# A change to a kernel

A Trainium2 kernel in Tile. Each change is traced through the code before it is run; then its result is given, and at the end why.

## The inputs

From the reference program:

~~~python
kernel_name = 'mk_adj_preln_d4_adj_64_76e23d'
~~~

The reference program's inputs, by name, type and shape:

~~~text
x: float32 [16, 1024, 64]
adj: float32 [16, 1024, 1024]
nodemask: bool [16, 1024]
L0_gnn_t: float32 []
L0_gnn_W1: float32 [128, 64]
L0_gnn_b1: float32 [64]
L0_gnn_W2: float32 [64, 64]
L0_gnn_b2: float32 [64]
L0_gnn_E1: float32 [128, 64]
L0_gnn_be1: float32 [64]
L0_gnn_E2: float32 [64, 1]
L0_gnn_be2: float32 [1]
L2_gnn_W1: float32 [64, 128]
L2_gnn_b1: float32 [128]
L2_gnn_W2: float32 [128, 64]
L2_gnn_b2: float32 [64]
L3_gnn_W_neighbors: float32 [64, 64]
L3_gnn_W_self: float32 [64, 64]
L3_gnn_bias: float32 [1, 64]
~~~

## The kernel

This version passes the check below. Parts that the changes do not touch are left out, as marked.

~~~python
from contextlib import ExitStack
import concourse.bass as bass
import concourse.tile as tile
from concourse import mybir
from concourse._compat import with_exitstack
F32 = mybir.dt.float32
F16 = mybir.dt.float16
BF = mybir.dt.bfloat16
I32 = mybir.dt.int32
U16 = mybir.dt.uint16
U8 = mybir.dt.uint8
AF = mybir.ActivationFunctionType
ALU = mybir.AluOpType
AX = mybir.AxisListType
P = 128
C = 64
NB = 8
N = 1024
G = 32
L = 32
NCG = 16
NK = 6
NP = 4
T_THRESH = 10.0
F_ID, F_SW, F_ROW, F_LIDX, F_SGN, F_S2, F_RK, F_END = 0, 128, 380, 385, 386, 387, 403, 915
B_SW, B_SW2, B_LB, B_END = 0, 252, 504, 3576
H_ID, H_OFF, H_ONE, H_G, H_PI, H_END = 0, 128, 256, 384, 516, 1028
I16 = mybir.dt.int16
GROUPS = [(0, 1, 38, 17), (1, 1, 20, 15), (2, 2, 18, 12), (4, 2, 16, 10), (6, 2, 13, 1)]
E_ID, E_ONE, E_CAP, E_LOW, E_CN, E_Q, E_END = 0, 128, 256, 264, 272, 280, 320
J_ID, J_BIG, J_OFF, J_ST, J_ROW, J_ONE, J_PI, J_NI, J_END = 0, 128, 256, 384, 896, 1920, 2048, 2176, 2184
PLACES = [22, 20, 18, 17, 16, 14, 13, 12]
PACKS = [(22, 2, 64), (24, 4, 32), (28, 10, 12)]
KB = 4
def _span(cap, low):
    return (low - 1) // 4, -(-3 * (cap - 1) // 4)
def _network(cap, low):
    n = 1
    while n < cap:
# ... lines 40 to 60 left out
def _patterns(items):
# ... lines 62 to 66 left out
            def run(start, v):
                row = [start]
                while (z := (*x[:2], row[-1][2] + v[0], row[-1][3] + v[1])) in left:
                    row.append(z)
                return row
# ... lines 72 to 85 left out
    return out
def _program(cap, low):
    home, out = [0] * cap, []
    for layer in _network(cap, low):
        for greater in (True, False):
            items = [(home[i], home[j], i, j) for i, j, a, b in layer if (a if greater else b)]
            out += [(greater, p) for p in _patterns(items)]
        for i, j, _, _ in layer:
            home[i] ^= 1
            home[j] ^= 1
    lo, hi = _span(cap, low)
    return out, _patterns([(home[q], 0, q, q - lo) for q in range(lo, hi + 1)])
QT = sum((_span(cap, low)[1] + 1 - _span(cap, low)[0]) * n for _, n, cap, low in GROUPS)
@with_exitstack
def general_path(ctx: ExitStack, tc: tile.TileContext, t: dict, out: bass.AP):
    nc = tc.nc
    x_in, adj, nodemask = t["x"], t["adj"], t["nodemask"]
    B = x_in.shape[0]
    const = ctx.enter_context(tc.tile_pool(name="const", bufs=1))
    loads = ctx.enter_context(tc.tile_pool(name="loads", bufs=3))
    graph = ctx.enter_context(tc.tile_pool(name="graph", bufs=1))
    nodes = ctx.enter_context(tc.tile_pool(name="nodes", bufs=2))
    srt = ctx.enter_context(tc.tile_pool(name="srt", bufs=2))
    wpool = ctx.enter_context(tc.tile_pool(name="wpool", bufs=2))
    work = ctx.enter_context(tc.tile_pool(name="work", bufs=2))
    rows = ctx.enter_context(tc.tile_pool(name="rows", bufs=1))
    psum = ctx.enter_context(tc.tile_pool(name="psum", bufs=1, space=bass.MemoryType.PSUM))
    dram = ctx.enter_context(tc.tile_pool(name="dram", bufs=2, space=bass.MemoryType.DRAM))
    def bank(dt=F32):
        return psum.tile([P, 2048 // mybir.dt.size(dt)], dt, tag="t", name="pt", bufs=2)
    def big(shape, dt):
        return work.tile(shape, dt, tag="big", name="big", bufs=4)
    def mid(shape, dt):
        return work.tile(shape, dt, tag="mid", name="mid", bufs=4)
    cf = const.tile([P, F_END], F32, name="cf")
    nc.sync.dma_start(cf, t["cf"])
    cb = const.tile([P, B_END], BF, name="cb")
    nc.scalar.dma_start(cb, t["cb"])
    ch = const.tile([P, H_END], F16, name="ch")
    nc.scalar.dma_start(ch, t["ch"])
    identf, identh = cf[:, F_ID:F_ID + P], ch[:, H_ID:H_ID + P]
# ... lines 127 to 133 left out
    def swin(table, o):
        return table[:, 124 - o:252 - o]
    sw_f, sw_b, sw_b256 = cf[:, F_SW:F_SW + 252], cb[:, B_SW:B_SW + 252], cb[:, B_SW2:B_SW2 + 252]
    eps = const.tile([P, 1], F32, name="eps")
    nc.vector.memset(eps, 1e-5)
    def weight(name, n):
        w = const.tile([n, t[name].shape[1]], F32, name=name)
        nc.gpsimd.dma_start(w, t[name])
        return w
    def column(name, n):
        w = const.tile([n, 1], F32, name=name)
        nc.gpsimd.dma_start(w, t[name].rearrange("(n o) -> n o", o=1))
        return w
    def along(name, src):
        w = const.tile([P, C], F32, name=name)
        nc.gpsimd.dma_start(w, bass.AP(tensor=src.tensor, offset=src.offset, ap=[[0, P], [1, C]]))
        return w[:, None, :].to_broadcast([P, NB, C])
    w01, w02 = weight("L0_gnn_W1", 2 * C), weight("L0_gnn_W2", C)
    b01, b02 = column("L0_gnn_b1", C), along("b02", t["L0_gnn_b2"])
    w21, w22 = weight("L2_gnn_W1", C), weight("L2_gnn_W2", P)
    b21, b22 = column("L2_gnn_b1", P), along("b22", t["L2_gnn_b2"])
    w3n, w3s = weight("L3_gnn_W_neighbors", C), weight("L3_gnn_W_self", C)
    b3 = along("b3", t["L3_gnn_bias"])
    mask8 = const.tile([B * NB, P], U8, name="mask8")
    nc.gpsimd.dma_start(mask8, nodemask.rearrange("b (i p) -> (b i) p", p=P))
    maskf = const.tile([B * NB, P], F32, name="maskf")
# ... lines 160 to 162 left out
    mask = const.tile([P, B, NB], F32, name="mask")
    nc.vector.tensor_copy(mask.rearrange("p b i -> p (b i)"), pm[:, :B * NB])
    def preln(x):
        ha = nodes.tile([P, NB, C + 1], F32, name="ha")
        s = nodes.tile([P, 4, NB], F32, name="stat")
        xc = mid([P, NB, C], F32)
        sq = mid([P, NB, C], F32)
        nc.vector.tensor_reduce(s[:, 0], x, AX.X, ALU.add)
        nc.vector.tensor_scalar(s[:, 1], s[:, 0], 1.0 / C, None, op0=ALU.mult)
        nc.vector.tensor_tensor(xc, x, s[:, 1, :, None].to_broadcast([P, NB, C]), ALU.subtract)
        nc.scalar.activation(sq, xc, AF.Square)
        nc.vector.tensor_reduce(s[:, 2], sq, AX.X, ALU.add)
        nc.scalar.activation(s[:, 3], s[:, 2], AF.Sqrt, bias=eps, scale=1.0 / C)
        nc.vector.reciprocal(s[:, 2], s[:, 3])
        nc.vector.tensor_tensor(xc, xc, s[:, 2, :, None].to_broadcast([P, NB, C]), ALU.mult)
        nc.vector.tensor_scalar(ha[:, :, :C], xc, 0.0, None, op0=ALU.max)
        nc.gpsimd.memset(ha[:, :, C:], 1.0)
        return ha
    def transposed(h, dst):
        for q in range(2):
            p = bank()
            for u in range(4):
                nc.tensor.transpose(p[:C, u * P:(u + 1) * P], h[:, 4 * q + u, :C], identf)
            nc.scalar.copy(dst[:, q * 512:(q + 1) * 512], p[:C, :])
    def messages(h, adjt, dst, p0):
        for q in range(2):
            p = bank()
            for j in range(NB):
                nc.tensor.matmul(p[p0:p0 + C, :], h[:, j, :C], adjt[:, j, q * 512:(q + 1) * 512],
                                 start=j == 0, stop=j == NB - 1)
            nc.scalar.copy(dst[:, q * 512:(q + 1) * 512], p[p0:p0 + C, :])
    def per_node(p, lhs, w):
        for i in range(NB):
            nc.tensor.matmul(p[:, i * C:(i + 1) * C], lhs[:, i * P:(i + 1) * P], w, start=True, stop=True)
        return p.rearrange("p (i c) -> p i c", c=C)
    def load_graph(b):
        adjt = graph.tile([P, NB, N], F32, name="adjt")
        validt = graph.tile([P, NB, N], F16, name="validt")
        rems = [work.tile([P, NB // 2, N], U8, tag="cd", name="rem") for _ in range(2)]
        for i in range(NB):
            a = loads.tile([P, N], F32, name="a")
# ... lines 204 to 218 left out
            si = nodes.tile([P, 2], I32, name="si")
            nc.vector.tensor_scalar(si[:, 0:1], cum[:, N - 1:N], 1.0, None, op0=ALU.add)
            nc.vector.tensor_scalar(si[:, 1:2], si[:, 0:1], 1, None, op0=ALU.arith_shift_right)
            sf = nodes.tile([P, 4], F32, name="sf")
# ... lines 223 to 241 left out
        deg = graph.tile([P, 3, NB], F32, name="deg")
# ... lines 243 to 248 left out
        return adjt, validt, deg[:, 2]
    def layer0(x, adjt):
        ha = preln(x)
        zt = big([P, N], F32)
        transposed(ha, zt[:C])
        messages(ha, adjt, zt[C:], C)
        th = big([C, N], F32)
# ... lines 256 to 259 left out
        dh = per_node(bank(), th, w02)
        nc.vector.tensor_tensor(x, x, b02, ALU.add)
        nc.vector.tensor_tensor(x, x, dh, ALU.add)
    def layer1(x, adjt):
        ha = preln(x)
        den = nodes.tile([P, NB], F32, name="den")
# ... lines 266 to 285 left out
    def network(key, pay):
        def exchange(a, b, lo, hi, pa, pb, plo, phi, shape):
# ... lines 288 to 292 left out
            m = srt.tile([P, 512], F16, name="sm", bufs=1)
            d = srt.tile([P, 512], F16, name="sd", bufs=1)
# ... lines 295 to 303 left out
        def fresh():
            return (srt.tile([P, 512], F32, name="sk"),
                    None if pay is None else srt.tile([P, 512], F16, name="sp"))
        def step(size, mirror):
            nonlocal key, pay
            h = size // 2
            k2, p2 = fresh()
            def halves(v):
                if v is None:
                    return None, None
                v = v.rearrange("p (u v) -> p u v", v=size)
                return v[:, :, :h], (v[:, :, size - 1:h - 1:-1] if mirror else v[:, :, h:])
            (a, b), (lo, hi), (pa, pb), (plo, phi) = map(halves, (key, k2, pay, p2))
            exchange(a, b, lo, hi, pa, pb, plo, phi, (512 // size, h))
            key, pay = k2, p2
# ... lines 319 to 343 left out
    def rank_nodes(ha):
        key = srt.tile([P, 512], F32, name="sk")
# ... lines 346 to 360 left out
        scratch = dram.tile([G, C, L], F32, name="scratch")
# ... lines 362 to 364 left out
        split = srt.tile([P, 3, NCG, L], BF, name="split", bufs=1)
# ... lines 366 to 369 left out
        key = srt.tile([P, 512], F32, name="sk")
# ... lines 371 to 385 left out
        buk = srt.tile([P, NB, NCG, 4], F16, name="buk", bufs=1)
        bits = srt.tile([P, NP, NB, NCG, 4], F16, name="bits", bufs=1)
# ... lines 388 to 398 left out
    def positions(validt):
        kb = rows.tile([P, NK, N], F16, name="kb")
        kr = rows.tile([P, 512], F16, name="kr")
        coef = rows.tile([P, 512], F32, name="coef")
# ... lines 403 to 422 left out
    def bucket_weights(cg, buk, bits):
        bk = buk[:, :, cg, None, :]
        oh = wpool.tile([P, NB, G + 1, 4], BF, name="oh")
        nc.vector.tensor_tensor(oh, bk.to_broadcast([P, NB, G + 1, 4]),
                                iota_g[:, None].to_broadcast([P, NB, G + 1, 4]), ALU.is_equal)
        below = wpool.tile([P, NB, G, 4], BF, name="below")
        nc.vector.tensor_tensor(below, bk.to_broadcast([P, NB, G, 4]),
                                iota_g[:, None, 1:].to_broadcast([P, NB, G, 4]), ALU.is_lt)
        edge = wpool.tile([P, NB, G, 4], BF, name="edge", bufs=1)
        nc.vector.tensor_tensor(edge, oh[:, :, 1:], oh[:, :, :G], ALU.subtract)
        pieces = [wpool.tile([P, NB, G, 4], BF, name="piece", bufs=5) for _ in range(NP)]
# ... lines 434 to 438 left out
    def ts(o, a, s0, op0, s1=None, op1=None):
        if op1 is None:
            nc.vector.tensor_scalar(o, a, s0, None, op0=op0)
        else:
            nc.vector.tensor_scalar(o, a, s0, s1, op0=op0, op1=op1)
    SHR, AND = ALU.logical_shift_right, ALU.bitwise_and
    def bit_counts(w):
        c1, c2, c4, u = (rows.tile([P, 512], U16, name=n) for n in ("c1", "c2", "c4", "tmp"))
        tt = nc.vector.tensor_tensor
        ts(u, w, 1, SHR, 0x5555, AND)
        tt(c1, w, u, ALU.subtract)
        ts(u, c1, 2, SHR, 0x3333, AND)
        ts(c2, c1, 0x3333, AND)
        tt(c2, c2, u, ALU.add)
        ts(u, c2, 4, SHR)
        tt(c4, c2, u, ALU.add)
        ts(c4, c4, 0x0F0F, AND)
        return c1, c2, c4, u
    def select_bit(w0, w1, r):
        tt = nc.vector.tensor_tensor
        m, s, v = (rows.tile([P, 512], U16, name=n) for n in ("m", "s", "v"))
        def descend(n, first=False):
            tt(m, r, v, ALU.is_ge)
            tt(v, v, m, ALU.mult)
            tt(r, r, v, ALU.subtract)
            if first:
                ts(s, m, float(n), ALU.mult)
            else:
                ts(v, m, float(n), ALU.mult)
                tt(s, s, v, ALU.add)
# ... lines 469 to 475 left out
        top = rows.tile([P, 512], U16, name="top")
# ... lines 477 to 485 left out
        place = rows.tile([P, 512], BF, name="place", bufs=2)
        tt(place, s, top, ALU.add)
        return place
    def quantiles(ha, validt, split, buk, bits, kb, kr, coef):
        res = nodes.tile([P, NB, C], F32, name="res", bufs=1)
        for cgp in range(NCG // 2):
            acc = [psum.tile([P, 512], F32, name=n) for n in ("cu", "h0", "h1")]
            below_k = []
            for tl in range(4):
# ... lines 495 to 497 left out
                cd = work.tile([P, 2 + NP, 512], F16, name="cd")
                for i, w in enumerate(weights):
                    p = psum.tile([P, 512], F32, name="pg", bufs=2)
# ... lines 501 to 508 left out
                for k in range(NK):
                    pr = work.tile([P, 1 + NP, 512], BF, name="pr")
# ... lines 511 to 518 left out
            w0, w1, r = (rows.tile([P, 512], U16, name=n) for n in ("w0", "w1", "r"))
# ... lines 520 to 523 left out
            val = psum.tile([P, 512], F32, name="val")
            for tl in range(4):
                g, h = divmod(tl, 2)
                cg = 2 * cgp + g
                if h == 0:
                    tab = work.tile([P, 3, L, 4], BF, name="tab")
# ... lines 530 to 553 left out
            def part(v, h):
                v = v[:, 4 * h:4 * h + 4, :C].rearrange("p f (c g) -> p f g c", g=NCG)
                return v[:, :, 2 * cgp:2 * cgp + 2, :]
# ... lines 557 to 559 left out
    def layer2(b, x, validt):
        ha = preln(x)
        split, buk, bits = rank_nodes(ha)
        res = quantiles(ha, validt, split, buk, bits, *positions(validt))
        rt = big([P, N], F32)
        transposed(res, rt[:C])
        h1 = big([P, N], F32)
# ... lines 567 to 574 left out
        nc.vector.tensor_tensor(x, x, o[:, 0], ALU.add)
    def layer3(x, adjt, inv_deg):
        ha = preln(x)
        ht = big([P, N], F32)
        transposed(ha, ht[:C])
        mt = big([C, N], F32)
        messages(ha, adjt, mt, 0)
        o = big([P, 2, NB, C], F32)
        zn = per_node(bank(), mt, w3n)
        nc.vector.tensor_tensor(o[:, 0], zn, inv_deg[:, :, None].to_broadcast([P, NB, C]), ALU.mult)
        zs = per_node(bank(), ht[:C], w3s)
# ... lines 586 to 588 left out
    for b in range(B):
        x = nodes.tile([P, NB, C], F32, name="x")
        nc.gpsimd.dma_start(x, x_in[b].rearrange("(i p) c -> p i c", p=P))
        adjt, validt, inv_deg = load_graph(b)
# ... lines 593 to 598 left out
def direct_path(ctx: ExitStack, tc: tile.TileContext, t: dict, out: bass.AP, flag):
    nc = tc.nc
    x_in, adj, nodemask = t["x"], t["adj"], t["nodemask"]
    B = x_in.shape[0]
    const = ctx.enter_context(tc.tile_pool(name="const", bufs=1))
    loads = ctx.enter_context(tc.tile_pool(name="loads", bufs=2))
    graph = ctx.enter_context(tc.tile_pool(name="graph", bufs=1))
    nodes = ctx.enter_context(tc.tile_pool(name="nodes", bufs=2))
    lists = ctx.enter_context(tc.tile_pool(name="lists", bufs=2))
    work = ctx.enter_context(tc.tile_pool(name="work", bufs=2))
    raws = ctx.enter_context(tc.tile_pool(name="raws", bufs=1))
    psum = ctx.enter_context(tc.tile_pool(name="psum", bufs=1, space=bass.MemoryType.PSUM))
    dram = ctx.enter_context(tc.tile_pool(name="dram", bufs=2, space=bass.MemoryType.DRAM))
    tt, ts, act = nc.vector.tensor_tensor, nc.vector.tensor_scalar, nc.scalar.activation
    cf = const.tile([P, E_END], F32, name="ef")
    nc.sync.dma_start(cf, t["ef"])
    ch = const.tile([P, J_END], F16, name="eh")
    nc.scalar.dma_start(ch, t["eh"])
    identf, onesf = cf[:, E_ID:E_ID + P], cf[:, E_ONE:E_ONE + P]
# ... lines 618 to 622 left out
    eps = const.tile([P, 1], F32, name="eps")
    nc.vector.memset(eps, 1e-5)
    zero = const.tile([1, C], F32, name="zero")
    nc.vector.memset(zero, 0.0)
    bad = const.tile([P, NB], F32, name="bad")
    nc.vector.memset(bad, 0.0)
    def weight(name, n):
        w = const.tile([n, t[name].shape[1]], F32, name=name)
        nc.gpsimd.dma_start(w, t[name])
        return w
    def column(name, n):
        w = const.tile([n, 1], F32, name=name)
        nc.gpsimd.dma_start(w, t[name].rearrange("(n o) -> n o", o=1))
        return w
    def along(name, src):
        w = const.tile([P, C], F32, name=name)
        nc.gpsimd.dma_start(w, bass.AP(tensor=src.tensor, offset=src.offset, ap=[[0, P], [1, C]]))
        return w[:, None, :].to_broadcast([P, NB, C])
    w01, w02 = weight("L0_gnn_W1", 2 * C), weight("L0_gnn_W2", C)
    b01, b02 = column("L0_gnn_b1", C), along("b02", t["L0_gnn_b2"])
    w21, w22 = weight("L2_gnn_W1", C), weight("L2_gnn_W2", P)
    b21, b22 = column("L2_gnn_b1", P), along("b22", t["L2_gnn_b2"])
    w3n, w3s = weight("L3_gnn_W_neighbors", C), weight("L3_gnn_W_self", C)
    b3 = along("b3", t["L3_gnn_bias"])
    mask8 = lists.tile([B * NB, P], U8, tag="ab", name="mask8")
    nc.gpsimd.dma_start(mask8, nodemask.rearrange("b (i p) -> (b i) p", p=P))
    maskf = lists.tile([B * NB, P], F32, tag="ab", name="maskf")
    nc.vector.tensor_copy(maskf, mask8)
    pm = psum.tile([P, 512], F32, tag="t", name="pt", bufs=3)
    nc.tensor.transpose(pm[:, :B * NB], maskf, identf[:B * NB, :B * NB])
    mask = const.tile([P, B, NB], F32, name="mask")
# ... lines 654 to 656 left out
    clk = Clock()
    def after(dve=0.0, pe=0.0, act=0.0, lat=0.3):
        clk.dve += dve
        at = clk.dve
        if pe:
            clk.pe = at = max(clk.pe, at) + pe
        if act:
            clk.act = at = max(clk.act, at) + act
        return at + lat
    def bank(dt=F32):
        return psum.tile([P, 2048 // mybir.dt.size(dt)], dt, tag="t", name="pt", bufs=3)
    def bank2():
        return psum.tile([P, N], F32, tag="t2", name="pt2", bufs=2)
    def big(u, shape):
        return work.tile(shape, F32, tag=f"big{u}", name="big", bufs=2)
    def mid(u, shape):
        return work.tile(shape, F32, tag=f"mid{u}", name="mid", bufs=2)
    def preln(u, x, ha):
        s = nodes.tile([P, 4, NB], F32, name="stat")
        xc = mid(u, [P, NB, C])
        sq = mid(u, [P, NB, C])
        nc.vector.tensor_reduce(s[:, 0], x, AX.X, ALU.add)
        ts(s[:, 1], s[:, 0], 1.0 / C, None, op0=ALU.mult)
        tt(xc, x, s[:, 1, :, None].to_broadcast([P, NB, C]), ALU.subtract)
        act(sq, xc, AF.Square)
        yield after(1.5, act=0.65)
        nc.vector.tensor_reduce(s[:, 2], sq, AX.X, ALU.add)
        act(s[:, 3], s[:, 2], AF.Sqrt, bias=eps, scale=1.0 / C)
        yield after(0.7, act=1.0)
        nc.vector.reciprocal(s[:, 2], s[:, 3])
        tt(xc, xc, s[:, 2, :, None].to_broadcast([P, NB, C]), ALU.mult)
        act(ha[:, :, :C], xc, AF.Relu)
        yield after(0.9, act=0.65)
    def transposed(h, dst):
        for q in range(2):
            p = bank()
            for u in range(4):
                nc.tensor.transpose(p[:C, u * P:(u + 1) * P], h[:, 4 * q + u, :C], identf)
            nc.scalar.copy(dst[:, q * 512:(q + 1) * 512], p[:C, :])
        clk.pe = max(clk.pe, clk.dve) + 3
        clk.act = max(clk.act, clk.pe) + 1.2
    def messages(h, adjt, dst, p0, n=C):
        p = bank2()
        for j in range(NB):
            for q in range(2):
                s = slice(q * 512, (q + 1) * 512)
                nc.tensor.matmul(p[p0:p0 + n, s], h[:, j, :n], adjt[:, j, s], start=j == 0, stop=j == NB - 1)
        nc.scalar.copy(dst, p[p0:p0 + n, :])
    def per_node(p, lhs, w):
        for i in range(NB):
            nc.tensor.matmul(p[:, i * C:(i + 1) * C], lhs[:, i * P:(i + 1) * P], w, start=True, stop=True)
        return p.rearrange("p (i c) -> p i c", c=C)
    state = [dict() for _ in range(B)]
    done = set()
    queued = []
    def load_rows(k):
        if k < B * NB:
            a = loads.tile([P, N], F32, name="a", bufs=3)
            nc.sync.dma_start(a, adj[k // NB, k % NB * P:(k % NB + 1) * P, :])
            queued.append(a)
    def adjacency(b):
        g = state[b]
        adjt = graph.tile([P, NB, N], F32, name="adjt")
        nb = graph.tile([P, NB, N], F16, name="nb")
        mn = nodes.tile([P, 3, NB], F32, name="mn")
        for i in range(NB):
# ... lines 723 to 726 left out
            for q in range(2):
                p = bank()
                for u in range(4):
                    j = 4 * q + u
                    nc.tensor.transpose(p[:, u * P:(u + 1) * P], a[:, j * P:(j + 1) * P], identf)
                nc.scalar.copy(adjt[:, 4 * q:4 * q + 4, i * P:(i + 1) * P],
                               p.rearrange("p (u m) -> p u m", m=P))
            load_rows(NB * b + i + 3)
# ... lines 735 to 738 left out
        g.update(adjt=adjt, at=clk.act)
        done.add(("rows", b))
        si = nodes.tile([P, 2, NB], I32, name="si")
        sf = nodes.tile([P, 4, NB], F32, name="sf")
# ... lines 743 to 752 left out
        gone = graph.tile([P, NB, N], F16, name="gone")
        def flipped(i):
            nbt = lists.tile([P, NB, P], F16, name="nbt")
            p = bank(F16)
            for j in range(NB):
                nc.tensor.transpose(p[:, j * P:(j + 1) * P], nb[:, i, j * P:(j + 1) * P], identh)
            nc.scalar.copy(nbt, p.rearrange("p (j m) -> p j m", m=P))
            return nbt
        nbt = flipped(0)
        waiting = None
        for i in range(NB):
            following = flipped(i + 1) if i + 1 < NB else None
            p = bank2()
            for j in range(NB):
                o, e = j * P, (j // 4 + 1) * 512
                nc.tensor.matmul(p[:, o:e], nbt[:, j, :], stair[:, :e - o], start=j % 4 == 0, stop=j % 4 == 3)
            ab = lists.tile([P, N], F16, name="ab")
            for q in range(2):
                s = slice(q * 512, (q + 1) * 512)
                act(ab[:, s], p[:, s], AF.Abs, bias=sf[:, 2 + q, i:i + 1], scale=2.0)
            nbt = following
            ready = after(0, pe=3.7, act=2.4)
            if waiting:
                yield waiting[2]
                ts(gone[:, waiting[0], :], waiting[1], sf[:, 1, waiting[0]:waiting[0] + 1], -1.0,
                   op0=ALU.is_equal, op1=ALU.mult)
                clk.dve += 0.5
            waiting = (i, ab, ready)
        yield waiting[2]
        ts(gone[:, waiting[0], :], waiting[1], sf[:, 1, waiting[0]:waiting[0] + 1], -1.0,
           op0=ALU.is_equal, op1=ALU.mult)
        clk.dve += 0.5
        keys_d = dram.tile([N, N], F16, name="keys_d")
        ms = nodes.tile([P, NB], F32, name="ms")
        for i in range(NB):
            p = bank2()
            for q in range(2):
# ... lines 790 to 797 left out
                if i // 4 == q:
                    nc.tensor.matmul(p[:, i * P:(i + 1) * P], identh, big_i, start=False, stop=True)
            act(nb[:, i, :], p, AF.Relu)
            nc.sync.dma_start(keys_d[i * P:(i + 1) * P], nb[:, i, :])
            act(p, p, AF.Sign, accum_out=ms[:, i:i + 1])
            yield after(0, pe=4.5, act=2.3) - 4.0
        mv = nodes.tile([P, NB], F32, name="mv")
        act(mv, ms, AF.Copy, bias=512.0, scale=0.5)
        yield clk.act + 0.3
        key = nodes.tile([P, NB], F32, name="key")
        nc.vector.scalar_tensor_tensor(key, ms, 512.0, cn8, op0=ALU.mult, op1=ALU.add)
        neg = nodes.tile([P, NB], F32, name="neg")
        ts(neg, key, -1.0, None, op0=ALU.mult)
        p = bank2()
        for q in range(2):
            spread = lists.tile([P, 4, P], F32, tag="ab", name="spread")
            tt(spread, identf[:, None, :].to_broadcast([P, 4, P]),
               key[:, 4 * q:4 * q + 4, None].to_broadcast([P, 4, P]), ALU.mult)
            nc.tensor.matmul(p[:, q * 512:(q + 1) * 512], onesf, spread.rearrange("p j m -> p (j m)"),
                             start=True, stop=True)
        over = nodes.tile([P, NB], F32, name="over")
        for i in range(NB):
            sink = lists.tile([P, N], F16, tag="ab", name="sink")
            act(sink, p, AF.Sign, bias=neg[:, i:i + 1], accum_out=over[:, i:i + 1])
        yield after(1.6, pe=1.3, act=10.5)
        pos = nodes.tile([P, NB], I32, name="pos", bufs=5)
        ts(pos, over, 0.5, 511.5, op0=ALU.mult, op1=ALU.add)
        pi = nodes.tile([P, 2, NB], I32, name="pi")
        ts(pi[:, 0], pos, P - 1, None, op0=ALU.bitwise_and)
        ts(pi[:, 1], pos, 7, None, op0=ALU.arith_shift_right)
        ph = nodes.tile([P, 2, NB], F16, name="ph")
        nc.vector.tensor_copy(ph, pi)
        low = lists.tile([P, NB, P], F16, tag="ab", name="low")
        tt(low, pidx[:, None, :].to_broadcast([P, NB, P]), ph[:, 0, :, None].to_broadcast([P, NB, P]), ALU.is_equal)
        high = nodes.tile([P, NB, NB], F16, name="high")
        tt(high, pidx[:, None, :NB].to_broadcast([P, NB, NB]), ph[:, 1, :, None].to_broadcast([P, NB, NB]),
           ALU.is_equal)
        both = nodes.tile([P, 2, NB, NB], F16, name="both")
# ... lines 836 to 841 left out
        m = nodes.tile([P, NB], F32, name="m", bufs=3)
        nc.scalar.copy(m, p[:, NB:2 * NB])
        yield after(2.3, pe=1.2, act=0.2) - 0.2
        node = nodes.tile([P, NB], I32, name="node", bufs=3)
# ... lines 846 to 849 left out
    def neighbour_lists(b):
        g = state[b]
        ks = []
        def load_keys(i):
            if i < NB:
                k = lists.tile([P, N], F16, name="k", bufs=KB)
                nc.gpsimd.indirect_dma_start(k, None, g["keys_d"],
                                             bass.IndirectOffsetOnAxis(ap=g["node"][:, i:i + 1], axis=0))
                clk.pool = max(clk.pool, clk.dve) + 1.3
                ks.append((k, clk.pool + 3.5))
# ... lines 860 to 862 left out
        found = lists.tile([P, total], F32, name="found", bufs=1)
        m = g["m"]
        o = 0
        for b0, n, cap, _ in GROUPS:
            for i in range(b0, b0 + n):
# ... lines 868 to 873 left out
                for r in range(1, -(-cap // 8)):
# ... lines 875 to 880 left out
                    most = nodes.tile([P, 8], U16, name="most")
# ... lines 882 to 888 left out
        index = lists.tile([P, total], I32, name="index")
        ts(index, found, -1.0, float(N), op0=ALU.mult, op1=ALU.add)
        pack_d = dram.tile([len(PACKS), P], I32, name="pack_d")
        pack = nodes.tile([P, len(PACKS)], I32, name="pack")
# ... lines 893 to 896 left out
        s = nodes.tile([P, 2, NB], F32, name="s")
# ... lines 898 to 901 left out
        at = nodes.tile([P, 3, NB], F32, name="at")
        for k in range(3):
            ts(at[:, k], m, (k + 1) / 4, -(k + 1) / 4, op0=ALU.mult, op1=ALU.add)
        far = lists.tile([P, 3, QT], F32, name="far", bufs=1)
        o = 0
        for b0, n, cap, low in GROUPS:
# ... lines 908 to 917 left out
        done.add(("index", b))
        yield after(1.7, act=1.7)
        wts = lists.tile([P, QT], F32, name="wts", bufs=3)
        tt(wts, far[:, 0], far[:, 2], ALU.add)
        tt(wts, wts, far[:, 1], ALU.add)
        clk.dve += 0.4
        g.update(wts=wts)
        done.add(("lists", b))
    def layers(b):
        g = state[b]
        adjt = g["adjt"]
        x = nodes.tile([P, NB, C], F32, name="x", bufs=3)
        nc.sync.dma_start(x, x_in[b].rearrange("(i p) c -> p i c", p=P))
        yield max(g["at"], clk.dve + 3)
        ha = nodes.tile([P, NB, C + 1], F32, name="ha")
        yield from preln(0, x, ha)
        zt = big(0, [P, N])
        transposed(ha, zt[:C])
        messages(ha, adjt, zt[C:], C)
        tt(x, x, b02, ALU.add)
        yield after(0.7, pe=10.5, act=1.1)
        th = big(0, [C, N])
        for q in range(2):
            p = bank()
            nc.tensor.matmul(p[:C, :], w01, zt[:, q * 512:(q + 1) * 512], start=True, stop=True)
            act(th[:, q * 512:(q + 1) * 512], p[:C, :], AF.Tanh, bias=b01)
        dh = per_node(bank(), th, w02)
        yield after(0, pe=1.3, act=2.8) + 2.8
        tt(x, x, dh, ALU.add)
        clk.dve += 0.7
        ha = nodes.tile([P, NB, C + 1], F32, name="ha")
# ... lines 949 to 955 left out
        adjt_d = dram.tile([NB, P, N], F32, name="adjt_d", bufs=5)
        deg = nodes.tile([P, 3, NB], F32, name="deg", bufs=5)
        for j in range(NB):
            act(adjt[:, j], adjt[:, j], AF.Copy, accum_out=deg[:, 0, j:j + 1])
            nc.sync.dma_start(adjt_d[j], adjt[:, j])
        done.add(("adjt", b))
        yield after(0, pe=10.5, act=1.1) + 2.5
        clk.act += 10
        den = nodes.tile([P, NB, 1], F32, name="den")
# ... lines 965 to 972 left out
        ha = nodes.tile([P, NB, C + 1], F32, name="h2", bufs=3)
# ... lines 974 to 983 left out
    def gathers(b):
        g = state[b]
        yield max(g["rows_at"], clk.pool)
        for k, (b0, n, cap, _) in enumerate(GROUPS):
            while not (b == 0 or ("sort", b - 1, k) in done):
                yield None
            raw = raws.tile([P, cap, n * C], F32, name=f"raw{k}")
# ... lines 991 to 997 left out
            if k == 0:
                packed = nodes.tile([P, len(PACKS) * C], F32, name="packed", bufs=1)
# ... lines 1000 to 1003 left out
                rows_d = dram.tile([len(PACKS), P, C], F32, name="rows_d")
# ... lines 1005 to 1024 left out
    def sum_set(dims):
        offsets = [0]
        for c, d, _ in dims:
            offsets = [o + d * k for o in offsets for k in range(c)]
        return offsets
    def view(v, first, dims, w):
        a = v[:, first, :]
        ap = [a.ap[0], *[[s * w, c] for c, s in dims if c > 1], [1, w]]
        if len(ap) > 2 and ap[-2][0] == w:
            ap[-2:] = [[1, w * ap[-2][1]]]
        return bass.AP(tensor=a.tensor, offset=a.offset, ap=ap)
    def sorts(b):
        g = state[b]
        agg_d = dram.tile([N, C], F32, name="agg_d")
        agg = nodes.tile([P, NB, C], F32, name="agg", bufs=1)
        for k, (b0, n, cap, low) in enumerate(GROUPS):
# ... lines 1041 to 1045 left out
            other = work.tile([P, cap, w], F32, tag="other", name="other", bufs=1)
# ... lines 1047 to 1066 left out
            half = nodes.tile([P, C], F32, name="half")
            sums = [agg[:, b0 + ii] for ii in range(n)] if n == 2 else [agg[:, b0], half]
            for e, (s, i, j) in enumerate(places):
                for ii in range(n):
# ... lines 1071 to 1087 left out
    def tail(b):
        g = state[b]
        x, ha, adjt_d = g["x"], g["h2"], g["adjt_d"]
        yield g["agg_at"]
        res = nodes.tile([P, NB, C], F32, name="res", bufs=1)
# ... lines 1093 to 1095 left out
        clk.pool = max(clk.pool, clk.dve) + 10.5
# ... lines 1097 to 1099 left out
        rt = big(1, [C, N])
        transposed(res, rt)
        h1 = big(1, [P, N])
        for q in range(2):
            p = bank()
            nc.tensor.matmul(p, w21, rt[:, q * 512:(q + 1) * 512], start=True, stop=True)
            act(h1[:, q * 512:(q + 1) * 512], p, AF.Relu, bias=b21)
        y = per_node(bank(), h1, w22)
        yield after(0, pe=2.2, act=1.5) + 3.2
        o = mid(1, [P, NB, C])
        tt(o, y, b22, ALU.add)
# ... lines 1111 to 1113 left out
        ats = []
        def load_part(k):
            if k < 2 * NB:
                a = loads.tile([P, 512], F32, name="at", bufs=3)
                nc.sync.dma_start(a, adjt_d[k % NB][:, k // NB * 512:(k // NB + 1) * 512])
                ats.append(a)
        for k in range(3):
            load_part(k)
        ha = nodes.tile([P, NB, C + 1], F32, name="ha")
        yield from preln(1, x, ha)
        ht = big(1, [C, N])
        transposed(ha, ht)
        zs = per_node(bank(), ht, w3s)
        tt(x, x, b3, ALU.add)
        yield after(0.7, pe=3, lat=0.5)
        tt(x, x, zs, ALU.add)
        clk.dve += 0.7
        mt = big(1, [C, N])
        for q in range(2):
            p = psum.tile([P, 512], F32, name="tm")
            for j in range(NB):
                k = NB * q + j
                nc.tensor.matmul(p[:C, :], ha[:, j, :C], ats[k], start=j == 0, stop=j == NB - 1)
                load_part(k + 3)
                clk.pe = max(clk.pe, clk.dve) + 0.65
                if j < NB - 1:
                    yield clk.dve + 2.0
            nc.scalar.copy(mt[:, q * 512:(q + 1) * 512], p[:C, :])
            yield after(0, act=0.6) + 0.1
        zn = per_node(bank(), mt, w3n)
        yield after(0, pe=2.6)
        o = mid(1, [P, NB, C])
        tt(o, zn, g["inv_deg"][:, :, None].to_broadcast([P, NB, C]), ALU.mult)
# ... lines 1147 to 1152 left out
    wcol = const.tile([P, 3], F32, name="wcol")
    for k, w in enumerate((0.25, 0.5, 0.25)):
        nc.vector.memset(wcol[:, k:k + 1], w)
    zcol = const.tile([P, 1], F32, name="zcol")
    nc.vector.memset(zcol, 0.0)
    programs = [_program(cap, low) for _, _, cap, low in GROUPS]
    h_ds = [dram.tile([N + 1, C], F32, name=f"h_d{k}", bufs=1) for k in range(3)]
    for h_d in h_ds:
        nc.gpsimd.dma_start(h_d[N:N + 1], zero)
    def over_graphs(step, *needs):
        for b in range(B):
            while any(b >= back and (what, b - back) not in done for what, back in needs):
                yield None
            yield from step(b)
# ... lines 1167 to 1174 left out
    for k in range(3):
        load_rows(k)
    with tc.manual_schedule():
        ready = [0.0] * len(streams)
# ... lines 1179 to 1194 left out
    one = nodes.tile([P, 1], F32, name="one")
# ... lines 1196 to 1200 left out
def kernel_body(ctx: ExitStack, tc: tile.TileContext, t: dict, out: bass.AP):
    nc = tc.nc
    pool = ctx.enter_context(tc.tile_pool(name="flag", bufs=1))
    flag = pool.tile([1, 1], I32, name="flag")
    direct_path(tc, t, out, flag)
    many = nc.values_load(flag[:1, :1], min_val=0, max_val=P)
    with tc.If(many > 0):
        general_path(tc, t, out)
# ... lines 1209 to 1214 left out
    for b0, n, cap, low in GROUPS:
# ... lines 1216 to 1272 left out
_INS = ['x', 'adj', 'nodemask', 'L0_gnn_W1', 'L0_gnn_b1', 'L0_gnn_W2', 'L0_gnn_b2', 'L2_gnn_W1', 'L2_gnn_b1',
        'L2_gnn_W2', 'L2_gnn_b2', 'L3_gnn_W_neighbors', 'L3_gnn_W_self', 'L3_gnn_bias']
def kernel(**inputs):
# ... lines 1276 to 1285 left out
    for name, a in given.items():
        arrays[f"in_{name}_dram"] = a
        t[name] = nc.dram_tensor(f"in_{name}_dram", a.shape, _mybir.dt.from_np(a.dtype), kind="ExternalInput").ap()
    out = nc.dram_tensor("out_0_dram", given["x"].shape, _mybir.dt.float32, kind="ExternalOutput").ap()
# ... lines 1290 to 1294 left out
~~~

## The check

Each version is built for the chip and then run in the instruction-level simulator with its race detector on. The run must end, and the outputs must be finite and agree with the reference within bounds. A version can fail by a data race, a semaphore race, a deadlock, NaN or inf, wrong values, a read of memory that it has not written, or a refusal by the build. The simulator fills memory that was never written with NaN and refuses most reads of bytes that still belong to an earlier tile. Tile gives a tile its slot at its first write; tiles of one tag take their slots in the order in which the code first writes them, while other ready work may be reordered; a deadlock over slots is found when the kernel is built. The race detector takes semaphore waits and drains, with what follows from them, as order. Queue order serves between TensorE's matmuls and transposes, except in the row-tile case below; on another engine it does not order a compute instruction's write after an earlier compute instruction's read, whatever the distance. It also counts as data races, when nothing orders them, two engines on one PSUM bank and 32-partition quadrant, reads included; two matmuls from different row tiles of one tiling mode into one bank and quadrant; and two Pool instructions in which different Q7 cores both read or both write the same 16 partitions, the cores being counted from each operand's start partition. A wait on an engine's compute instruction covers its earlier compute instructions. Most reads of SBUF or PSUM bytes last written under another tensor's name are refused, padding included.

## Change 1, to the kernel above

~~~diff
--- before.py
+++ after.py
@@ -630,23 +630,29 @@
         w = const.tile([n, t[name].shape[1]], F32, name=name)
         nc.gpsimd.dma_start(w, t[name])
         return w
-    def column(name, n):
-        w = const.tile([n, 1], F32, name=name)
-        nc.gpsimd.dma_start(w, t[name].rearrange("(n o) -> n o", o=1))
+    def column(name, n, twice=1):
+        w = const.tile([twice * n, 1], F32, name=name)
+        for u in range(twice):
+            nc.gpsimd.dma_start(w[u * n:(u + 1) * n], t[name].rearrange("(n o) -> n o", o=1))
+        return w
+    def both_halves(name):
+        w = const.tile([P, t[name].shape[1]], F32, name=name)
+        for u in range(2):
+            nc.gpsimd.dma_start(w[u * C:(u + 1) * C], t[name])
         return w
     def along(name, src):
         w = const.tile([P, C], F32, name=name)
         nc.gpsimd.dma_start(w, bass.AP(tensor=src.tensor, offset=src.offset, ap=[[0, P], [1, C]]))
         return w[:, None, :].to_broadcast([P, NB, C])
-    w01, w02 = weight("L0_gnn_W1", 2 * C), weight("L0_gnn_W2", C)
-    b01, b02 = column("L0_gnn_b1", C), along("b02", t["L0_gnn_b2"])
-    w21, w22 = weight("L2_gnn_W1", C), weight("L2_gnn_W2", P)
+    w01, w02 = weight("L0_gnn_W1", 2 * C), both_halves("L0_gnn_W2")
+    b01, b02 = column("L0_gnn_b1", C, 2), along("b02", t["L0_gnn_b2"])
+    w21, w22 = both_halves("L2_gnn_W1"), weight("L2_gnn_W2", P)
     b21, b22 = column("L2_gnn_b1", P), along("b22", t["L2_gnn_b2"])
-    w3n, w3s = weight("L3_gnn_W_neighbors", C), weight("L3_gnn_W_self", C)
+    w3n, w3s = both_halves("L3_gnn_W_neighbors"), both_halves("L3_gnn_W_self")
     b3 = along("b3", t["L3_gnn_bias"])
-    mask8 = lists.tile([B * NB, P], U8, tag="ab", name="mask8")
+    mask8 = lists.tile([B * NB, P], U8, tag="nbt", name="mask8")
     nc.gpsimd.dma_start(mask8, nodemask.rearrange("b (i p) -> (b i) p", p=P))
-    maskf = lists.tile([B * NB, P], F32, tag="ab", name="maskf")
+    maskf = lists.tile([B * NB, P], F32, tag="ab", name="maskf", bufs=1)
     nc.vector.tensor_copy(maskf, mask8)
     pm = psum.tile([P, 512], F32, tag="t", name="pt", bufs=3)
     nc.tensor.transpose(pm[:, :B * NB], maskf, identf[:B * NB, :B * NB])
@@ -668,7 +674,7 @@
     def bank2():
         return psum.tile([P, N], F32, tag="t2", name="pt2", bufs=2)
     def big(u, shape):
-        return work.tile(shape, F32, tag=f"big{u}", name="big", bufs=2)
+        return work.tile(shape, F32, tag=f"big{u}", name="big", bufs=1)
     def mid(u, shape):
         return work.tile(shape, F32, tag=f"mid{u}", name="mid", bufs=2)
     def preln(u, x, ha):
@@ -702,18 +708,29 @@
                 s = slice(q * 512, (q + 1) * 512)
                 nc.tensor.matmul(p[p0:p0 + n, s], h[:, j, :n], adjt[:, j, s], start=j == 0, stop=j == NB - 1)
         nc.scalar.copy(dst, p[p0:p0 + n, :])
+    def paired(h, dst):
+        p = bank()
+        for q in range(4):
+            nc.tensor.transpose(p[:, q * P:(q + 1) * P], h[:, 2 * q:2 * q + 2, :].rearrange("p u c -> p (u c)"), identf)
+        nc.scalar.copy(dst, p)
+        clk.pe = max(clk.pe, clk.dve) + 1.5
+        clk.act = max(clk.act, clk.pe) + 0.7
     def per_node(p, lhs, w):
         for i in range(NB):
-            nc.tensor.matmul(p[:, i * C:(i + 1) * C], lhs[:, i * P:(i + 1) * P], w, start=True, stop=True)
+            nc.tensor.matmul(p[:, i * C:(i + 1) * C], lhs(i), w(i), start=True, stop=True)
         return p.rearrange("p (i c) -> p i c", c=C)
+    def by_pairs(v):
+        return lambda i: v[i % 2 * C:i % 2 * C + C, i // 2 * P:(i // 2 + 1) * P]
+    def by_halves(v):
+        return lambda i: v[i // 4 * C:i // 4 * C + C, i % 4 * P:(i % 4 + 1) * P]
     state = [dict() for _ in range(B)]
     done = set()
     queued = []
     def load_rows(k):
-        if k < B * NB:
-            a = loads.tile([P, N], F32, name="a", bufs=3)
-            nc.sync.dma_start(a, adj[k // NB, k % NB * P:(k % NB + 1) * P, :])
-            queued.append(a)
+        if k < B * NB // 2:
+            a = loads.tile([P, 2, N], F32, name="a", bufs=2)
+            nc.sync.dma_start(a, adj[k // 4, k % 4 * 2 * P:(k % 4 + 1) * 2 * P, :].rearrange("(u p) n -> p u n", p=P))
+            queued.extend((a[:, 0], a[:, 1]))
     def adjacency(b):
         g = state[b]
         adjt = graph.tile([P, NB, N], F32, name="adjt")
@@ -731,7 +748,8 @@
                     nc.tensor.transpose(p[:, u * P:(u + 1) * P], a[:, j * P:(j + 1) * P], identf)
                 nc.scalar.copy(adjt[:, 4 * q:4 * q + 4, i * P:(i + 1) * P],
                                p.rearrange("p (u m) -> p u m", m=P))
-            load_rows(NB * b + i + 3)
+            if i % 2:
+                load_rows((NB * b + i) // 2 + 2)
             for q in range(2):
                 s = slice(q * 512, (q + 1) * 512)
                 act(nb[:, i, s], nb[:, i, s], AF.Copy, accum_out=mn[:, q, i:i + 1])
@@ -766,20 +784,19 @@
             for j in range(NB):
                 o, e = j * P, (j // 4 + 1) * 512
                 nc.tensor.matmul(p[:, o:e], nbt[:, j, :], stair[:, :e - o], start=j % 4 == 0, stop=j % 4 == 3)
-            ab = lists.tile([P, N], F16, name="ab")
             for q in range(2):
                 s = slice(q * 512, (q + 1) * 512)
-                act(ab[:, s], p[:, s], AF.Abs, bias=sf[:, 2 + q, i:i + 1], scale=2.0)
+                act(gone[:, i, s], p[:, s], AF.Abs, bias=sf[:, 2 + q, i:i + 1], scale=2.0)
             nbt = following
             ready = after(0, pe=3.7, act=2.4)
             if waiting:
-                yield waiting[2]
-                ts(gone[:, waiting[0], :], waiting[1], sf[:, 1, waiting[0]:waiting[0] + 1], -1.0,
+                yield waiting[1]
+                ts(gone[:, waiting[0], :], gone[:, waiting[0], :], sf[:, 1, waiting[0]:waiting[0] + 1], -1.0,
                    op0=ALU.is_equal, op1=ALU.mult)
                 clk.dve += 0.5
-            waiting = (i, ab, ready)
-        yield waiting[2]
-        ts(gone[:, waiting[0], :], waiting[1], sf[:, 1, waiting[0]:waiting[0] + 1], -1.0,
+            waiting = (i, ready)
+        yield waiting[1]
+        ts(gone[:, waiting[0], :], gone[:, waiting[0], :], sf[:, 1, waiting[0]:waiting[0] + 1], -1.0,
            op0=ALU.is_equal, op1=ALU.mult)
         clk.dve += 0.5
         keys_d = dram.tile([N, N], F16, name="keys_d")
@@ -798,7 +815,8 @@
                 if i // 4 == q:
                     nc.tensor.matmul(p[:, i * P:(i + 1) * P], identh, big_i, start=False, stop=True)
             act(nb[:, i, :], p, AF.Relu)
-            nc.sync.dma_start(keys_d[i * P:(i + 1) * P], nb[:, i, :])
+            if i % 2:
+                nc.sync.dma_start(keys_d[(i - 1) * P:(i + 1) * P].rearrange("(u p) n -> p u n", p=P), nb[:, i - 1:i + 1])
             act(p, p, AF.Sign, accum_out=ms[:, i:i + 1])
             yield after(0, pe=4.5, act=2.3) - 4.0
         mv = nodes.tile([P, NB], F32, name="mv")
@@ -810,14 +828,14 @@
         ts(neg, key, -1.0, None, op0=ALU.mult)
         p = bank2()
         for q in range(2):
-            spread = lists.tile([P, 4, P], F32, tag="ab", name="spread")
+            spread = lists.tile([P, 4, P], F32, tag="ab", name="spread", bufs=1)
             tt(spread, identf[:, None, :].to_broadcast([P, 4, P]),
                key[:, 4 * q:4 * q + 4, None].to_broadcast([P, 4, P]), ALU.mult)
             nc.tensor.matmul(p[:, q * 512:(q + 1) * 512], onesf, spread.rearrange("p j m -> p (j m)"),
                              start=True, stop=True)
         over = nodes.tile([P, NB], F32, name="over")
         for i in range(NB):
-            sink = lists.tile([P, N], F16, tag="ab", name="sink")
+            sink = lists.tile([P, N], F16, tag="ab", name="sink", bufs=1)
             act(sink, p, AF.Sign, bias=neg[:, i:i + 1], accum_out=over[:, i:i + 1])
         yield after(1.6, pe=1.3, act=10.5)
         pos = nodes.tile([P, NB], I32, name="pos", bufs=5)
@@ -827,7 +845,7 @@
         ts(pi[:, 1], pos, 7, None, op0=ALU.arith_shift_right)
         ph = nodes.tile([P, 2, NB], F16, name="ph")
         nc.vector.tensor_copy(ph, pi)
-        low = lists.tile([P, NB, P], F16, tag="ab", name="low")
+        low = lists.tile([P, NB, P], F16, tag="ab", name="low", bufs=1)
         tt(low, pidx[:, None, :].to_broadcast([P, NB, P]), ph[:, 0, :, None].to_broadcast([P, NB, P]), ALU.is_equal)
         high = nodes.tile([P, NB, NB], F16, name="high")
         tt(high, pidx[:, None, :NB].to_broadcast([P, NB, NB]), ph[:, 1, :, None].to_broadcast([P, NB, NB]),
@@ -936,13 +954,13 @@
         messages(ha, adjt, zt[C:], C)
         tt(x, x, b02, ALU.add)
         yield after(0.7, pe=10.5, act=1.1)
-        th = big(0, [C, N])
+        th = mid(0, [P, 512])
+        p = bank()
         for q in range(2):
-            p = bank()
-            nc.tensor.matmul(p[:C, :], w01, zt[:, q * 512:(q + 1) * 512], start=True, stop=True)
-            act(th[:, q * 512:(q + 1) * 512], p[:C, :], AF.Tanh, bias=b01)
-        dh = per_node(bank(), th, w02)
-        yield after(0, pe=1.3, act=2.8) + 2.8
+            nc.tensor.matmul(p[q * C:(q + 1) * C, :], w01, zt[:, q * 512:(q + 1) * 512], start=True, stop=True)
+        act(th, p, AF.Tanh, bias=b01)
+        dh = per_node(bank(), by_halves(th), lambda i: w02[i // 4 * C:i // 4 * C + C])
+        yield after(0, pe=1.3, act=2.1) + 2.8
         tt(x, x, dh, ALU.add)
         clk.dve += 0.7
         ha = nodes.tile([P, NB, C + 1], F32, name="ha")
@@ -957,7 +975,8 @@
         deg = nodes.tile([P, 3, NB], F32, name="deg", bufs=5)
         for j in range(NB):
             act(adjt[:, j], adjt[:, j], AF.Copy, accum_out=deg[:, 0, j:j + 1])
-            nc.sync.dma_start(adjt_d[j], adjt[:, j])
+            if j % 2:
+                nc.sync.dma_start(adjt_d[j - 1:j + 1].rearrange("u p n -> p u n"), adjt[:, j - 1:j + 1])
         done.add(("adjt", b))
         yield after(0, pe=10.5, act=1.1) + 2.5
         clk.act += 10
@@ -1097,14 +1116,14 @@
         yield clk.pool + 3.5
         tt(res, res, ha[:, :, :C], ALU.add)
         clk.dve += 0.7
-        rt = big(1, [C, N])
-        transposed(res, rt)
-        h1 = big(1, [P, N])
-        for q in range(2):
+        rt = mid(1, [P, 512])
+        paired(res, rt)
+        h1 = big(1, [P, 2, 512])
+        for u in range(2):
             p = bank()
-            nc.tensor.matmul(p, w21, rt[:, q * 512:(q + 1) * 512], start=True, stop=True)
-            act(h1[:, q * 512:(q + 1) * 512], p, AF.Relu, bias=b21)
-        y = per_node(bank(), h1, w22)
+            nc.tensor.matmul(p, w21[u * C:(u + 1) * C], rt[u * C:(u + 1) * C], start=True, stop=True)
+            act(h1[:, u], p, AF.Relu, bias=b21)
+        y = per_node(bank(), lambda i: h1[:, i % 2, i // 2 * P:(i // 2 + 1) * P], lambda i: w22)
         yield after(0, pe=2.2, act=1.5) + 3.2
         o = mid(1, [P, NB, C])
         tt(o, y, b22, ALU.add)
@@ -1113,34 +1132,34 @@
         clk.dve += 2.1
         ats = []
         def load_part(k):
-            if k < 2 * NB:
-                a = loads.tile([P, 512], F32, name="at", bufs=3)
-                nc.sync.dma_start(a, adjt_d[k % NB][:, k // NB * 512:(k // NB + 1) * 512])
+            if k < NB:
+                a = loads.tile([P, N], F32, name="at", bufs=3)
+                nc.sync.dma_start(a, adjt_d[k])
                 ats.append(a)
         for k in range(3):
             load_part(k)
-        ha = nodes.tile([P, NB, C + 1], F32, name="ha")
+        ha = nodes.tile([P, NB, C], F32, name="ha")
         yield from preln(1, x, ha)
-        ht = big(1, [C, N])
-        transposed(ha, ht)
-        zs = per_node(bank(), ht, w3s)
+        ht = mid(1, [P, 512])
+        paired(ha, ht)
+        zs = per_node(bank(), by_pairs(ht), lambda i: w3s[i % 2 * C:i % 2 * C + C])
         tt(x, x, b3, ALU.add)
         yield after(0.7, pe=3, lat=0.5)
         tt(x, x, zs, ALU.add)
         clk.dve += 0.7
-        mt = big(1, [C, N])
-        for q in range(2):
-            p = psum.tile([P, 512], F32, name="tm")
-            for j in range(NB):
-                k = NB * q + j
-                nc.tensor.matmul(p[:C, :], ha[:, j, :C], ats[k], start=j == 0, stop=j == NB - 1)
-                load_part(k + 3)
-                clk.pe = max(clk.pe, clk.dve) + 0.65
-                if j < NB - 1:
-                    yield clk.dve + 2.0
-            nc.scalar.copy(mt[:, q * 512:(q + 1) * 512], p[:C, :])
-            yield after(0, act=0.6) + 0.1
-        zn = per_node(bank(), mt, w3n)
+        p = psum.tile([P, 512], F32, name="tm")
+        for j in range(NB):
+            for q in range(2):
+                nc.tensor.matmul(p[q * C:(q + 1) * C, :], ha[:, j, :], ats[j][:, q * 512:(q + 1) * 512],
+                                 start=j == 0, stop=j == NB - 1)
+            load_part(j + 3)
+            clk.pe = max(clk.pe, clk.dve) + 1.3
+            if j < NB - 1:
+                yield clk.dve + 4.0
+        mt = mid(1, [P, 512])
+        nc.scalar.copy(mt, p)
+        yield after(0, act=0.6) + 0.1
+        zn = per_node(bank(), by_halves(mt), lambda i: w3n[i // 4 * C:i // 4 * C + C])
         yield after(0, pe=2.6)
         o = mid(1, [P, NB, C])
         tt(o, zn, g["inv_deg"][:, :, None].to_broadcast([P, NB, C]), ALU.mult)
@@ -1172,7 +1191,7 @@
         over_graphs(neighbour_lists, ("keys", 0), ("gathers", 2), ("sorts", 3)),
         over_graphs(sorts, ("lists", 0)),
     ]
-    for k in range(3):
+    for k in range(2):
         load_rows(k)
     with tc.manual_schedule():
         ready = [0.0] * len(streams)
~~~

### Trace

1. The diff, hunk by hunk.
- Constants: `column` gains `twice`. `both_halves` loads a 64-row weight into partitions 0-63 and 64-127 (`w02`, `w21`, `w3n`, `w3s`); `column` with `twice` makes `b01` as [128,1]. `mask8` moves to tag `nbt`; `maskf` stays on `ab` with bufs=1.
- `big`: tags `big0` and `big1` drop to one slot.
- New `paired`, `by_pairs`, `by_halves`; `per_node` takes operand functions; `load_rows` loads [P,2,N] tiles `a`, bufs=2.
- `adjacency`: `load_rows` is called on odd i.
- The tile `ab` is removed; Abs writes `gone[:, i, s]` and the `ts` runs in place.
- `keys_d` is stored in pairs.
- `spread`, `sink`, `low`: tag `ab`, bufs=1.
- `layers`: `th` becomes `mid0` [P,512]; both matmuls go into one bank; `per_node` uses halves.
- `adjt_d` is stored in pairs.
- `tail`, layer 2: `rt` on `mid1`, `h1` on `big1` as [P,2,512].
- `tail`, layer 3: `at` becomes [P,N], `ha` [P,NB,C], `ht` and `mt` on `mid1`, one `tm` bank, two `per_node` calls with sliced operands.
- Prologue: two `load_rows` calls.

2. Constants. Two DMAs write disjoint rows `w[0:64]` and `w[64:128]`, so every row is written before use. `mask8` (tag `nbt`) and `maskf` (tag `ab`) must be live together for `tensor_copy(maskf, mask8)`; they now sit on different tags, so the single `ab` slot is enough. `maskf` is released by its transpose into `pm`.

3. Row loads. The prologue issues k=0,1, which queue row blocks 0-3 of graph 0. For b=0, i=1 gives k=2 (rows 512:768, blocks 4,5), i=3 gives k=3, i=5 gives k=4 (`k // 4` = 1, graph 1, blocks 0,1), i=7 gives k=5. Does k=2 find a slot? It needs the slot of k=0, whose last printed readers are the transposes of block 1, written just above the call. The guard `k < B * NB // 2` stops at the last pair. The lines that fetch `a` from `queued` are left out.

4. Tag `ab` with one slot. The order is `spread` q=0, its matmul, `spread` q=1, its matmul, eight `sink` tiles, then `low`. Each tile's readers are written before the next tile's first write, so no cycle forms in the printed lines; the reader of `low` is left out. `gone[:, i, s]` is fully written by the two Abs activations before `ts` reads it, with identical input and output ranges.

5. Paired stores. At i=1, `keys_d[0:256]` viewed as `p u n` matches `nb[:, 0:2]`; at i=7, rows 768:1024 match `nb[:, 6:8]`. Both blocks have had their Relu by then. `adjt_d[j-1:j+1]` at j=1,3,5,7 covers all eight blocks in the same manner. The SBUF side keeps partitions in dim 0.

6. `big0` with one slot. `zt` is the only printed `big(0, …)` tile now that `th` is on `mid0`. Both `preln` tiles `xc` and `sq` have been read by then, so `th` gets one of the two slots. Lines 949-955 are left out.

7. The Tanh bank. q=0 writes `p[0:64, :]`, q=1 writes `p[64:128, :]`; both use `w01` and `zt` from partition 0 with K=128. These are column tiles on quadrants 0-1 and 2-3. The Trainium skill, "PSUM — Partial Sum Buffer", states that a first matmul clears written-bits only in the quadrants it writes, and that different column tiles may share a bank. `b01` has 128 rows to match `act(th, p, …)`. This place is sound.

8. `dh = per_node(bank(), by_halves(th), …)`. One `bank()` call gives one 2 KiB bank for all eight matmuls.
- i=0: `th[0:64, 0:128]`, `w02[0:64]`, output `p[:, 0:64]`.
- i=3: `th[0:64, 384:512]`, `w02[0:64]`, output `p[:, 192:256]`.
- i=4: `th[64:128, 0:128]`, `w02[64:128]`, output `p[:, 256:320]`.
- i=7: `th[64:128, 384:512]`, `w02[64:128]`, output `p[:, 448:512]`.
The values are right: nodes 512 onward sit in the upper half. The Trainium skill, "TensorE: Matmul & The Clock Gate", takes the row tile from the operands' start partition and says that matmuls in distinct row groups run concurrently. All eight have K=64 and M=128, one tiling mode, with row 0 for i=0-3 and row 64 for i=4-7. Each output spans all four quadrants of the same bank. In the passing version every `lhs` and `w` started at partition 0, so only one row tile was used.

9. Does anything order i=4 after i=3? The loop holds only the matmul, with no drain and no other engine's instruction between. The outputs are disjoint columns, so there is no data dependency. Matmul i=4 waits on the Tanh that wrote `th` and on the DMA of `w02[64:128]`; neither follows from matmul i=3. Tile gives two TensorE instructions on one bank queue order only, and the check does not accept queue order across row tiles. The PSUM page cited in step 7 leaves synchronisation of row tiles on one bank to software. This is the bank conflict that the check counts, met in `layers(0)`.

10. `tail`, layer 2. `paired` transposes `res[:, 2q:2q+2, :]`, 128 contiguous columns, so block 2q+u lands in partitions 64u to 64u+63, columns 128q onward. The two K=64 matmuls use rows 0 and 64, but `p = bank()` stands inside the loop, so each has its own tile. `h1[:, i % 2, i // 2 * P:…]` for i=5 is u=1, q=2, block 5. These matmuls have K=128 from partition 0, a single row tile.

11. `mid1` with two slots. `rt` is released after the `h1` matmuls; `o`, `xc`, `sq`, `ht`, `mt`, `o` follow, each after the readers of the tile two places back, except the first `o`, whose last readers are left out. `ha` with C columns makes the `(u c)` merge contiguous.

12. `zs` uses `by_pairs`: i=0 starts at partition 0, i=1 at 64, i=2 at 0, all into one bank. That is the fault of step 9 at every trip. `zn` with `by_halves(mt)` repeats it between i=3 and i=4.

13. The `tm` bank holds two open groups, q=0 on partitions 0-63 and q=1 on 64-127, both K=128. The start of q=1 clears bits only in quadrants 2-3, so both sums accumulate. `load_part(j + 3)` reuses the slot of `ats[j]` after its two matmuls.

14. Space. Tag `a` grows from 12288 to 16384 bytes, `at` from 6144 to 12288: plus 10240. `ab` drops 2048, `big0` and `big1` 4096 each: minus 10240. The extra constant rows cost no bytes per partition. The printed net is zero.

15. Weighing. No printed line gives a build refusal or a slot cycle, although several single-slot tags have users in omitted lines. The cross-row-tile writes into one bank are present on every schedule, first in `dh` of graph 0, then in `zs` and `zn`. The forecast is a data race on a PSUM bank.

Verdict before the run: it fails with a data race (chance of passing: 7 in 100).

### Result

The version failed with a data race.

~~~text
PsumBankConflict: PSUM bank conflict (core 0): PE WRITE(pt_554) and the earlier PE WRITE(pt_554) both use PSUM bank 2, partitions 0-31, and nothing orders them: the earlier instruction is PE instruction #381 and engine PE is only synchronized with PE instructions through #377. PSUM collision: two Tensor Engine matmuls from different row tiles (stationary operands at SBUF partitions 0 and 64, tiling mode 64x128) write the same PSUM bank quadrant (partitions 0-127 and 0-127) without ordering. The PE array runs different row tiles of one tiling mode concurrently; on trn2 this is NRT error 1004 (PSUM_COLLISION) at 4 or more fp32 columns per matmul and silently wrong sums at 1-2 columns.
Prior Instruction I-558 :  PE Matmult out=[dt.float32@pt_554_set+192:[[512, 128], [1, 64]]] in=[dt.float32@L0_gnn_W2_97_set:[[64, 64], [1, 64]], dt.float32@mid_549_set+384:[[512, 64], [1, 128]]] start_tensor_calc=True stop_tensor_calc=True tile_size=(64, 128) tile_position=(0, 0) 
Current Instruction I-559 :  PE Matmult wait:S[DMASW2_49]>=16 out=[dt.float32@pt_554_set+256:[[512, 128], [1, 64]]] in=[dt.float32@L0_gnn_W2_97_set+4096:[[64, 64], [1, 64]], dt.float32@mid_549_set+32768:[[512, 64], [1, 128]]] start_tensor_calc=True stop_tensor_calc=True tile_size=(64, 128) tile_position=(64, 0) 
Current Instruction Traceback:
  File
~~~

## Trying a fix

Step 9 found it, with steps 8 and 12. I-558 is `dh` at i=3: `pt_554` +192, `mid_549` +384, tile_position (0, 0). I-559 is i=4: +256, `mid_549` +32768, tile_position (64, 0). Each row tile needs its own bank, in `dh`, `zs` and `zn`.

~~~diff
--- before.py
+++ after.py
@@ -720,8 +720,16 @@
             nc.tensor.matmul(p[:, i * C:(i + 1) * C], lhs(i), w(i), start=True, stop=True)
         return p.rearrange("p (i c) -> p i c", c=C)
+    def per_row_tile(v, w):
+        p = bank2()
+        for k in range(4):
+            for r in range(2):
+                o = r * 512 + k * C
+                nc.tensor.matmul(p[:, o:o + C], v[r * C:(r + 1) * C, k * P:(k + 1) * P], w[r * C:(r + 1) * C],
+                                 start=True, stop=True)
+        return p.rearrange("p (r z) -> p r z", z=512)[:, :, :4 * C]
     def by_pairs(v):
-        return lambda i: v[i % 2 * C:i % 2 * C + C, i // 2 * P:(i // 2 + 1) * P]
+        return v.rearrange("p r (k c) -> p k r c", c=C)
     def by_halves(v):
-        return lambda i: v[i // 4 * C:i // 4 * C + C, i % 4 * P:(i % 4 + 1) * P]
+        return v.rearrange("p r (k c) -> p r k c", c=C)
     state = [dict() for _ in range(B)]
     done = set()
@@ -960,7 +968,8 @@
             nc.tensor.matmul(p[q * C:(q + 1) * C, :], w01, zt[:, q * 512:(q + 1) * 512], start=True, stop=True)
         act(th, p, AF.Tanh, bias=b01)
-        dh = per_node(bank(), by_halves(th), lambda i: w02[i // 4 * C:i // 4 * C + C])
+        dh = by_halves(per_row_tile(th, w02))
+        xv = x.rearrange("p (r k) c -> p r k c", k=4)
+        tt(xv, xv, dh, ALU.add)
         yield after(0, pe=1.3, act=2.1) + 2.8
-        tt(x, x, dh, ALU.add)
         clk.dve += 0.7
         ha = nodes.tile([P, NB, C + 1], F32, name="ha")
@@ -1143,8 +1152,9 @@
         ht = mid(1, [P, 512])
         paired(ha, ht)
-        zs = per_node(bank(), by_pairs(ht), lambda i: w3s[i % 2 * C:i % 2 * C + C])
+        zs = by_pairs(per_row_tile(ht, w3s))
         tt(x, x, b3, ALU.add)
+        xv = x.rearrange("p (k r) c -> p k r c", r=2)
+        tt(xv, xv, zs, ALU.add)
         yield after(0.7, pe=3, lat=0.5)
-        tt(x, x, zs, ALU.add)
         clk.dve += 0.7
         p = psum.tile([P, 512], F32, name="tm")
@@ -1160,8 +1170,10 @@
         nc.scalar.copy(mt, p)
         yield after(0, act=0.6) + 0.1
-        zn = per_node(bank(), by_halves(mt), lambda i: w3n[i // 4 * C:i // 4 * C + C])
+        zn = by_halves(per_row_tile(mt, w3n))
+        o = mid(1, [P, NB, C])
+        for r in range(2):
+            tt(o[:, 4 * r:4 * r + 4], zn[:, r],
+               g["inv_deg"][:, 4 * r:4 * r + 4, None].to_broadcast([P, 4, C]), ALU.mult)
         yield after(0, pe=2.6)
-        o = mid(1, [P, NB, C])
-        tt(o, zn, g["inv_deg"][:, :, None].to_broadcast([P, NB, C]), ALU.mult)
         tt(x, x, o, ALU.add)
         clk.dve += 1.4
~~~

Row 0 writes only the first bank of a `bank2` tile and row 64 only the second, so no bank meets both. PSUM stays at 3 + 4 + 1 = 8 banks and SBUF is unchanged. The reads move before the yields, so no other stream meets a `t2` slot held by one of these three products. The risks are the four-dimensional views, the row order of `zs`, and a second fault in left-out lines, such as single-slot `big0` or `ab`, that the first one hid. Chance of passing: 77 in 100.

The patched version passed the check.

The pass bears out row tiles kept in separate banks (not run on a chip). It is a cure: rows 0 and 64 can still overlap, now in the two banks of one `bank2` tile, and the change's packing stays. It takes a second bank per product and drops the yield between matmuls and read. The view-order and hidden-fault risks did not show. The `zs` and `zn` hunks, mended alike, were not tested alone; no further printed place needs mending.

## Why change 1 failed

The rule that decides the case is in the Trainium skill, "PSUM — Partial Sum Buffer": different row tiles may not write one bank quadrant together, and software must order them. Before the change every `per_node` operand started at partition 0, so one row tile wrote the bank and queue order served.

A chip would be harmed too: the skill measures error 1004 from 4 fp32 columns per matmul, and these have 64 (not run on a chip).

The trace in hindsight. Steps 8 and 9 decided it and hold. Of the two dependencies that step 9 names, I-559 itself prints only a DMA wait.

The runs settle the doubts of steps 6, 11, 14 and 15: the build accepted the space and found no slot cycle, and the patched version passed with those tags and sizes unchanged. Steps 3, 4, 6 and 11 rested partly on left-out lines, as did "first in `dh` of graph 0"; the message names `L0_gnn_W2` but no graph. The first run stopped before the conflicts of step 12, and the patched version removed them together with the one in `dh`, so no run showed them.

To carry over. When a change packs data into both partition halves and slices matmul operands at partitions 0 and 64, list each matmul's start partition and output bank. Different row tiles of one tiling mode writing one bank quadrant need separate banks or an order between them beyond the queue's; a single K=128 matmul with a block-diagonal weight would avoid the second row tile.
